# A change to a kernel

A Trainium2 kernel in raw Bass. Each change is traced through the code before it is run; then its result is given, and at the end why.

## The inputs

From the reference program:

~~~python
kernel_name = 'mk_gnn_resnorm_d4_gnn_r8_2f9f11'
~~~

The reference program's inputs, by name, type and shape:

~~~text
x: float32 [12500, 128]
src: int32 [200000]
dst: int32 [200000]
edge_attr_64: float32 [200000, 64]
edge_type_3: int32 [200000]
edge_weight: float32 [200000]
L0_gnn_bn1_gamma: float32 [128]
L0_gnn_bn1_beta: float32 [128]
L0_gnn_bn1_mean: float32 [128]
L0_gnn_bn1_var: float32 [128]
L0_gnn_W1: float32 [128, 128]
L0_gnn_b1: float32 [128]
L0_gnn_bn2_gamma: float32 [256]
L0_gnn_bn2_beta: float32 [256]
L0_gnn_bn2_mean: float32 [256]
L0_gnn_bn2_var: float32 [256]
L0_gnn_W2: float32 [256, 128]
L0_gnn_b2: float32 [128]
L1_gnn_We1: float32 [64, 128]
L1_gnn_be1: float32 [128]
L1_gnn_We2: float32 [128, 128]
L1_gnn_be2: float32 [128]
L1_gnn_Wt: float32 [1, 128]
L1_gnn_bt: float32 [128]
L1_gnn_Wn1: float32 [256, 128]
L1_gnn_bn1: float32 [128]
L1_gnn_Wn2: float32 [128, 128]
L1_gnn_bn2: float32 [128]
L2_gnn_W1: float32 [128, 128]
L2_gnn_b1: float32 [128]
L2_gnn_W2: float32 [128, 128]
L2_gnn_b2: float32 [128]
L3_gnn_Wq: float32 [128, 128]
L3_gnn_Wk: float32 [128, 128]
L3_gnn_Wv: float32 [128, 128]
L3_gnn_attn_lin: float32 [1, 4, 64]
L3_gnn_edge_embed_table: float32 [3, 128]
L3_gnn_Wout: float32 [128, 128]
L3_gnn_bout: float32 [128]
~~~

## The kernel

This version passes the check below. Parts that the changes do not touch are left out, as marked.

~~~python
import concourse.bass as bass
from concourse import mybir
from contextlib import ExitStack
F32, I32, BF16 = mybir.dt.float32, mybir.dt.int32, mybir.dt.bfloat16
ALU = mybir.AluOpType
ACT = mybir.ActivationFunctionType
AX = mybir.AxisListType
N, F, E = 12500, 128, 200000
H, HD, KINDS, EC = 4, 32, 3, 64
NP, NW, WB = 125, 100, 10
NPAIR = NW // (2 * WB)
TE = 128
FULL, REM = E // TE, E % TE
# ... lines 14 to 17 left out
CHT, CHR = FULL // TE, FULL % TE
BP, BC = 112, NT // 112
# ... lines 20 to 23 left out
BN_EPS, LN_EPS, DEN_EPS, MAX_FLOOR, FAR = 1e-3, 1e-5, 1e-10, -100.0, 2.0 ** 100
SLOPE = 0.2
RW = F + 2 * H
TW = F + H + KINDS * H
NACC = 99 * 128
AW = F + 4
NACCS = 4
CLEARS = 9
# ... lines 32 to 34 left out
        self.sem, self.base = sem, 0
    def at(self, n):
        return self.base + n
    def close(self, n):
        self.base += n
class Chain:
    def __init__(self, eng, count, per=0, i=0):
        self.eng, self.count, self.offset, self.n = eng, count, per * i if per else 0, 0
    def link(self, instruction):
        self.n += 1
        instruction.then_inc(self.count.sem, 1)
        self.eng.wait_ge(self.count.sem, self.count.base + self.n + self.offset)
# ... lines 47 to 50 left out
def build(nc, a, out, ctx):
    def sb(name, shape, dt=F32, at=ctx):
        return at.enter_context(nc.sbuf_tensor(name, shape, dt))
    def dram(name, shape):
        return nc.dram_tensor(name, shape, F32, kind="Internal").ap()
    def count(name):
        return Count(ctx.enter_context(nc.semaphore(name)))
    x_state = [dram(f"x_state{n}", [N, F]) for n in range(2)]
    table = [dram(f"table{n}", [N, F]) for n in range(2)]
    table3 = dram("table3", [N, TW])
    runs = dram("runs", [TE * NT, F])
    runs3 = dram("runs3", [TE * NT, RW])
# ... lines 63 to 68 left out
    acc = [dram(f"acc{k}", [NACC, AW]) for k in range(NACCS)]
    kd_edge = dram("kd_edge", [NCH * TE * TE + NP * TE, H])
    kd_rows = dram("kd_rows", [N, H])
    ident = sb("ident", [128, 128])
    iota_run = sb("iota_run", [128, 128])
    ones = sb("ones", [128, 128])
    kd_node = sb("kd_node", [NP, NW, H])
    zeros = sb("zeros", [128, 128])
    eps_ln = sb("eps_ln", [128, 1])
# ... lines 78 to 80 left out
    through = sb("through", [128, NT])
    last_row = sb("last_row", [BP, BC], I32)
    node_row = sb("node_row", [NP, NW + 2 * WB], I32)
    degree = sb("degree", [NP, NW])
    inv_count = sb("inv_count", [NP, NW])
    dinv = sb("dinv", [NP, NW])
# ... lines 87 to 91 left out
    row_buf = sb("row_buf", [NP, 2, WB], I32)
    ps = ctx.enter_context(nc.psum_tensor("ps", [128, 8 * 512], F32))
    def bank(n, k=1):
        return ps[:, n * 512:(n + k) * 512]
    loaded = [count(f"loaded{s}") for s in range(2)]
    stored = [count(f"stored{s}") for s in range(2)]
    tab_stored = [count(f"tab_stored{s}") for s in range(2)]
    gathered = [count(f"gathered{s}") for s in range(4)]
    idx_ready = [count(f"idx_ready{s}") for s in range(4)]
    onehot_ready = [count(f"onehot_ready{s}") for s in range(2)]
    sums_ready = [count(f"sums_ready{s}") for s in range(2)]
    evacuated = [count(f"evacuated{s}") for s in range(2)]
    scattered = [count(f"scattered{k}") for k in range(NACCS)]
# ... lines 105 to 110 stand in the diff
             "variance deviation normed normed_turned normed_turned_out table_product table_out "
# ... lines 112 to 118 stand in the diff
        t = sb("w_" + name, shape)
        mat[name] = t
        loads.append((t, src))
        return t
    loads = []
    for n in ("bn1_gamma", "bn1_beta", "bn1_mean", "bn1_var"):
        weight(n, [F, 1], a["L0_gnn_" + n].rearrange("(p o) -> p o", o=1))
    for n in ("bn2_gamma", "bn2_beta", "bn2_mean", "bn2_var"):
# ... lines 127 to 129 left out
    for n, key in (("b1_rows", "L0_gnn_b1"), ("b2_rows", "L0_gnn_b2"), ("nb1_rows", "L1_gnn_bn1"),
                   ("nb2_rows", "L1_gnn_bn2"), ("gcn_b2_rows", "L2_gnn_b2"), ("bout_rows", "L3_gnn_bout")):
# ... lines 132 to 149 left out
    bn2_scale, bn2_shift = sb("bn2_scale", [F, 2]), sb("bn2_shift", [F, 2])
    score_w = sb("score_w", [F, (2 + KINDS) * H])
# ... lines 152 to 174 left out
        def _(dve):
            nc.vector.memset(edge_i[:, 0, CHT:NCH, :], int(PAD_DST))
            nc.vector.memset(edge_i[:, 1:3, CHT:NCH, :], 0)
        @block.sync
        def _(sp):
            for t, s in loads:
                full = t[:, :] if len(t.shape) == 2 else t[:, :, :]
                sp.dma_start(full, s, allow_slow_non_contiguous=True).then_inc(setup_dma.sem, 16)
            setup_dma.close(16 * len(loads))
            sp.wait_ge(setup_dma.sem, setup_dma.at(0))
    with nc.Block() as block:
        @block.sync
        def _(sp):
            n = 0
            for k, key in enumerate(("dst", "src", "edge_type_3")):
                v = a[key]
                whole, rest = CHT * TE * TE, CHR * TE
# ... lines 192 to 201 left out
        def _(act):
            act.wait_ge(c["dve_setup"].sem, c["dve_setup"].at(2))
            nc.scalar.activation(bn1_scale[:, :], bn1_shift[:, :], ACT.Sqrt)
            nc.scalar.activation(bn2_scale[:, :], bn2_shift[:, :], ACT.Sqrt).then_inc(c["act_setup"].sem, 1)
# ... lines 206 to 233 left out
    with nc.Block() as block:
        @block.vector
        def _(dve):
# ... lines 237 to 253 left out
            for k in range(NCH):
                wide = min(TE, NT - k * TE)
# ... lines 256 to 259 left out
                                          ).then_inc(c["x_turned_out"].sem, 1)
            dve_chain.close(ch.n)
        @block.tensor
        def _(pe):
            pe.wait_ge(c["dve_setup"].sem, c["dve_setup"].at(1))
            for k in range(NCH):
                for j, s in enumerate((edge_f[:, 0, k, :], edge_f[:, 1, k, :], ranks[:, k, :])):
                    n = 3 * k + j
                    if n >= 8:
                        pe.wait_ge(c["x_turned_out"].sem, c["x_turned_out"].at(n - 7))
                    nc.tensor.transpose(bank(n % 8)[:, 0:128], s, ident[:, :]).then_inc(c["pe_setup"].sem, 1)
# ... lines 271 to 325 left out
        def _(sp):
            sp.wait_ge(c["pool_setup"].sem, c["pool_setup"].at(4))
            wide = NACC // 128 // CLEARS
            sp.dma_start(by_run.rearrange("(p a b) f -> p a (b f)", p=128, a=CLEARS),
                         blank[:, 0:wide * F].unsqueeze(1).to_broadcast([128, CLEARS, wide * F])).then_inc(setup_dma.sem, 16)
            setup_dma.close(16)
            sp.wait_ge(setup_dma.sem, setup_dma.at(0))
# ... lines 333 to 340 left out
                pe.wait_ge(c["x_turned_out"].sem, c["x_turned_out"].at(q + 1))
                nc.tensor.matmul(bank(4 + q)[:, 0:WIDE], pick[:, 1, :], rank_T[:, q * WIDE:(q + 1) * WIDE],
                                 start=True, stop=True).then_inc(c["normed_turned"].sem, 1)
# ... lines 344 to 356 left out
                        ins.then_inc(c["x_turned_out"].sem, 1)
            ins.then_inc(c["dve_setup"].sem, 1)
            dve.wait_ge(c["dve_setup"].sem, c["dve_setup"].at(1))
            dve.sem_inc(c["x_turned_out"].sem, 1)
            for q in range(4):
                dve.wait_ge(c["normed_turned"].sem, c["normed_turned"].at(q + 1))
# ... lines 363 to 407 left out
    before = sb("before", [NP, NP], at=work)
# ... lines 409 to 451 left out
            nc.vector.tensor_copy(held[:, :], tmp_n[:, NW - 1:NW]).then_inc(c["x_turned_out"].sem, 1)
            dve.wait_ge(c["x_turned"].sem, c["x_turned"].at(1))
# ... lines 454 to 471 left out
        def _(pe):
            pe.wait_ge(c["pool_setup"].sem, c["pool_setup"].at(1))
            pe.wait_ge(c["x_turned_out"].sem, c["x_turned_out"].at(1))
            nc.tensor.matmul(bank(0)[0:NP, 0:1], before[:, :], held[:, :], start=True, stop=True
                             ).then_inc(c["x_turned"].sem, 1)
# ... lines 477 to 492 left out
        def _(act):
            nc.scalar.activation(dinv[:, :], dinv[:, :], ACT.Sqrt)
# ... lines 495 to 502 left out
    def nodes(t):
        return t.rearrange("(p w) f -> p w f", p=NP)
    def rows(t, wide=F):
        return t[0:NP, :].unsqueeze(1).to_broadcast([NP, WB, wide])
    def by_window(t, i, s):
        return t[:, bass.ds(i * 2 * WB + s * WB, WB)].unsqueeze(2).to_broadcast([NP, WB, F])
    def node_phase(kind, x_in, x_out, tab_in, tab_out, pre_only=False):
        buf = ExitStack()
        wide = RW if kind == "L3" else F
        run_rows = runs3 if kind == "L3" else runs
        xb = sb(kind + "_xb", [NP, 2, WB, F], at=buf)
        agg = sb(kind + "_agg", [NP, 2, WB, wide], at=buf)
        own = sb(kind + "_own", [NP, 2, WB, F], at=buf)
        res = sb(kind + "_res", [NP, WB, F], at=buf)
        nx = sb(kind + "_nx", [NP, 2, WB, F], at=buf)
        stats = sb(kind + "_stats", [NP, WB, 6], at=buf)
        mv = sb(kind + "_mv", [NP, WB, 2], at=buf)
        std = sb(kind + "_std", [NP, WB], at=buf)
        turned = sb(kind + "_turned", [F, 2, WB, NP], at=buf)
        tw = TW if kind == "L2b" else F
        tab = sb(kind + "_tab", [NP, 2, WB, tw], at=buf)
        fac = sb(kind + "_fac", [NP, WB, 3 * H], at=buf) if kind == "L3" else None
        pT = bank(0, 3)[:, 0:WB * 128].rearrange("p (w n) -> p w n", w=WB)
        pM = bank(3, 3)[:, 0:WB * 128].rearrange("p (w n) -> p w n", w=WB)
        pS = bank(6, 1)[:, 0:WB * 20].rearrange("p (w n) -> p w n", w=WB)
        has_agg = kind not in ("pre", "L0")
        parts = sb(kind + "_parts", [NP, 2, NACCS, WB, AW], at=buf) if kind == "L0" else None
        has_x = kind != "L2a"
        has_own = kind in ("L2a", "L2b")
        has_norm = kind in ("L0", "L1", "L2b", "L3")
        has_table = kind != "L3"
        n_loads = 16 * (has_x + has_own + NACCS * (kind == "L0"))
        dve_per = 0
        def window(i, s):
            return bass.ds(i * 2 * WB + s * WB, WB)
        with nc.Block() as block:
# ... lines 539 to 551 left out
                        sp.wait_ge(c["normed"].sem, c["normed"].at(2 * i + s + 1))
                        sp.dma_start(nodes(x_out)[:, window(i, s), :], nx[:, s, :, :]).then_inc(stored[s].sem, 16)
                    if has_table and kind != "pre":
                        sp.wait_ge(c["table_out"].sem, c["table_out"].at(2 * i + s + 1))
# ... lines 556 to 561 left out
                        sp.wait_ge(c["batch_done"].sem, c["batch_done"].at(2 * i + s + 1))
# ... lines 563 to 576 left out
                            pool.wait_ge(c["table_out"].sem, c["table_out"].at(2 * i + s + 1))
# ... lines 578 to 599 left out
                def turn(source, s, ready, n, done):
                    pe.wait_ge(c[ready].sem, c[ready].at(n))
                    for j in range(WB):
                        ins = nc.tensor.transpose(pT[:, j, 0:NP], source[:, s, j, 0:F] if s is not None else source[:, j, 0:F],
                                                  ident[0:NP, 0:NP])
                    ins.then_inc(c[done].sem, 1)
# ... lines 606 to 613 left out
                                pe.wait_ge(c["x_turned_out"].sem, c["x_turned_out"].at(n + 1))
                            elif kind == "L1":
                                pe.wait_ge(c["normed_turned_out"].sem, c["normed_turned_out"].at(n))
# ... lines 617 to 620 left out
                            pe.wait_ge(c["agg_turned_out"].sem, c["agg_turned_out"].at(n + 1))
                        elif kind == "pre":
                            pe.wait_ge(c["x_turned_out"].sem, c["x_turned_out"].at(n + 1))
                        if kind in ("L0", "L1", "L3"):
                            if has_table:
                                pe.wait_ge(c["table_out"].sem, c["table_out"].at(n))
# ... lines 627 to 631 left out
                                    nc.tensor.matmul(pM[0:NP, j, :], turned[:, 0, j, :], m["W2"][:, 0, :], start=True, stop=False)
                                    ins = nc.tensor.matmul(pM[0:NP, j, :], turned[:, 1, j, :], m["W2"][:, 1, :], start=False, stop=True)
                                else:
                                    ins = nc.tensor.matmul(pM[0:NP, j, :], turned[:, 1, j, :], w[:, :], start=True, stop=True)
                            ins.then_inc(c["product"].sem, 1)
                        if has_norm and has_table:
                            turn(nx, s, "normed", n + 1, "normed_turned")
                            pe.wait_ge(c["normed_turned_out"].sem, c["normed_turned_out"].at(n + 1))
# ... lines 640 to 642 left out
                                pe.wait_ge(c["table_out"].sem, c["table_out"].at(n))
                            elif kind in ("L0", "L1"):
                                pe.wait_ge(c["product_out"].sem, c["product_out"].at(n + 1))
                            else:
                                pe.wait_ge(c["table_out"].sem, c["table_out"].at(n))
# ... lines 648 to 653 left out
                            ins.then_inc(c["table_product"].sem, 1)
            @block.scalar
            def _(act):
                with act.Fori(0, NPAIR) as i:
                    for s in range(2):
# ... lines 659 to 661 left out
                            act.wait_ge(c["x_turned"].sem, c["x_turned"].at(n + 1))
                            act.wait_ge(c["table_product"].sem, c["table_product"].at(n))
                            nc.scalar.activation(turned[:, 0, :, :], pT[:, :, 0:NP], ACT.Identity, bias=sh, scale=sc
                                                 ).then_inc(c["x_turned_out"].sem, 1)
                        if kind == "L3":
                            act.wait_ge(c["exponent"].sem, c["exponent"].at(n + 1))
                            nc.scalar.activation(fac[:, :, H:2 * H], fac[:, :, H:2 * H], ACT.Exp).then_inc(c["exponent_out"].sem, 1)
                        if kind not in ("pre", "L2b"):
                            act.wait_ge(c["agg_turned"].sem, c["agg_turned"].at(n + 1))
                            if kind == "L0":
                                nc.scalar.activation(turned[:, 1, :, :], pT[:, :, 0:NP], ACT.Identity, bias=bn2_shift[:, 1:2],
                                                     scale=bn2_scale[:, 1:2]).then_inc(c["agg_turned_out"].sem, 1)
                            elif kind == "L2a":
                                act.wait_ge(c["table_product"].sem, c["table_product"].at(n))
                                nc.scalar.activation(turned[:, 1, :, :], pT[:, :, 0:NP], ACT.Relu, bias=m["gcn_b1"][:, 0:1]
                                                     ).then_inc(c["agg_turned_out"].sem, 1)
                            elif kind in ("L1", "L3"):
                                nc.scalar.activation(turned[:, 1, :, :], pT[:, :, 0:NP], ACT.Copy
                                                     ).then_inc(c["agg_turned_out"].sem, 1)
                        if kind == "L0":
                            act.wait_ge(c["product_out"].sem, c["product_out"].at(n + 1))
                            nc.scalar.activation(res[:, :, :], res[:, :, :], ACT.Gelu).then_inc(c["activated"].sem, 1)
                        if kind == "L2b":
                            act.wait_ge(c["product_out"].sem, c["product_out"].at(n + 1))
# ... lines 686 to 698 left out
            def _(dve):
# ... lines 700 to 704 left out
                with dve.Fori(0, NPAIR) as i:
                    for s in range(2):
# ... lines 707 to 716 left out
                        if kind == "L0":
                            dve.wait_ge(loaded[s].sem, loaded[s].at(n_loads * (i + 1)))
                            dve.sem_inc(pause.sem, 1)
                            whole = parts[:, s, :, :, :].rearrange("p k w f -> p k (w f)")
# ... lines 721 to 754 left out
                        if kind == "L3":
                            top, f, den = fac[:, :, 0:H], fac[:, :, H:2 * H], fac[:, :, 2 * H:3 * H]
                            got_m, got_d = agg[:, s, :, F + H:F + 2 * H], agg[:, s, :, F:F + H]
# ... lines 758 to 764 left out
                            for j in range(WB):
                                hj = agg[:, s, j, 0:F].rearrange("p (h d) -> p h d", h=H)
# ... lines 767 to 788 left out
                        if has_table:
# ... lines 790 to 796 left out
                            if kind == "L0":
                                nc.vector.tensor_tensor(tab[:, s, :, :], pM[0:NP, :, :], rows(m["nb1_rows"]), ALU.add
                                                        ).then_inc(c["table_out"].sem, 1)
                            if kind in ("L1", "L2a"):
                                nc.vector.tensor_tensor(tab[:, s, :, :], pM[0:NP, :, :], by_window(dinv, i, s), ALU.mult
                                                        ).then_inc(c["table_out"].sem, 1)
                            if kind == "L2b":
                                nc.vector.tensor_copy(tab[:, s, :, 0:F], pM[0:NP, :, :])
                                nc.vector.tensor_copy(kd_node[:, window(i, s), :], pS[0:NP, :, (1 + KINDS) * H:(2 + KINDS) * H])
                                nc.vector.tensor_copy(tab[:, s, :, F:TW], pS[0:NP, :, 0:(1 + KINDS) * H]
                                                      ).then_inc(c["table_out"].sem, 1)
                        if has_agg:
                            ahead = bass.ds((i * 2 + 2) * WB + s * WB, WB)
                            nc.vector.tensor_copy(row_buf[:, s, :], node_row[:, ahead]).then_inc(idx_ready[s].sem, 1)
                        dve.sem_inc(c["batch_done"].sem, 1)
# ... lines 812 to 815 left out
        if has_agg or kind == "pre":
            for s in range(2):
                gathered[s].close(16 * WB * NPAIR)
                idx_ready[s].close(NPAIR + has_agg)
        for s in range(2):
            loaded[s].close(n_loads * NPAIR)
            stored[s].close(16 * NPAIR * has_norm)
            tab_stored[s].close(16 * NPAIR * (has_table and kind != "pre"))
        ran = ["batch_done"]
        ran += {"pre": ["x_turned", "x_turned_out", "residual"],
                "L0": ["x_turned", "x_turned_out", "agg_scaled", "agg_turned", "agg_turned_out", "product", "product_out", "activated"],
                "L1": ["agg_turned", "agg_turned_out", "product", "product_out"],
                "L2a": ["agg_scaled", "agg_turned", "agg_turned_out"],
                "L2b": ["product_out", "activated"],
                "L3": ["exponent", "exponent_out", "agg_scaled", "agg_turned", "agg_turned_out", "product", "residual"]}[kind]
        ran += ["variance", "deviation", "normed"] * has_norm + ["normed_turned", "normed_turned_out"] * (has_norm and has_table)
# ... lines 832 to 837 stand in the diff
    def edge_pass(name, tab_in):
        buf = ExitStack()
        got = sb(name + "_got", [TE, 2, HB, F], at=buf)
        onehot = sb(name + "_onehot", [TE, 2, HB, TE], at=buf)
        sums = sb(name + "_sums", [TE, 2, HB, F], at=buf)
        with nc.Block() as block:
            @block.gpsimd
            def _(pool):
                with pool.Fori(0, NPASS) as i:
                    for s in range(2):
                        pool.wait_ge(idx_ready[s].sem, idx_ready[s].at(i + 1))
                        pool.sem_inc(pause.sem, 1)
                        for t in range(HB):
                            nc.gpsimd.indirect_dma_start(got[:, s, t, :], None, tab_in, bass.IndirectOffsetOnAxis(
                                ap=idx_buf[:, s, t:t + 1], axis=0)).then_inc(gathered[s].sem, 16)
            @block.vector
            def _(dve):
                with dve.Fori(0, NPASS) as i:
                    for s in range(2):
                        dve.wait_ge(sums_ready[s].sem, sums_ready[s].at(4 * i))
                        dve.sem_inc(pause.sem, 1)
                        nc.vector.tensor_copy(idx_buf[:, s, :], src_T[:, halves(i, s)]).then_inc(idx_ready[s].sem, 1)
# ... lines 860 to 864 left out
                        ins.then_inc(onehot_ready[s].sem, 1)
            @block.tensor
            def _(pe):
                with pe.Fori(0, NPASS) as i:
                    for s in range(2):
                        pe.wait_ge(onehot_ready[s].sem, onehot_ready[s].at(i + 1))
                        pe.wait_ge(gathered[s].sem, gathered[s].at(16 * HB * (i + 1)))
# ... lines 872 to 888 left out
            def _(sp):
                with sp.Fori(0, NPASS) as i:
                    for s in range(2):
                        sp.wait_ge(evacuated[s].sem, evacuated[s].at(4 * (i + 1)))
                        sp.dma_start(run_view[:, halves(i, s), :], sums[:, s, :, :]).then_inc(stored[s].sem, 16)
                for s in range(2):
                    sp.wait_ge(stored[s].sem, stored[s].at(16 * NPASS))
# ... lines 896 to 940 left out
            def _(sp):
                with sp.Fori(0, NPASS) as i:
                    for s in range(2):
                        sp.wait_ge(sums_ready[s].sem, sums_ready[s].at(HB * i))
                        sp.sem_inc(pause.sem, 1)
                        source_load(sp, i, s)
                        tile_loads(sp, 0, i, s)
# ... lines 948 to 1080 left out
            def _(pool):
                for k in range(BC):
                    nc.gpsimd.indirect_dma_start(lasts[:, k, :], None, runs, bass.IndirectOffsetOnAxis(
                        ap=last_row[:, k:k + 1], axis=0)).then_inc(gathered[0].sem, 16)
            @block.sync
            def _(sp):
                sp.dma_start(firsts[:, :, :], first_rows).then_inc(loaded[0].sem, 16)
                sp.wait_ge(c["residual"].sem, c["residual"].at(1))
                sp.dma_start(first_rows, firsts[:, :, :]).then_inc(stored[0].sem, 16)
                sp.wait_ge(stored[0].sem, stored[0].at(16))
# ... lines 1091 to 1127 left out
    def wait(eng, semaphore, n):
        if not isinstance(n, int) or n > 0:
            eng.wait_ge(semaphore.sem, semaphore.at(n))
# ... lines 1131 to 1142 left out
            def _(dve):
                nc.vector.memset(time_f[:, CHT:NCH, :], 0.0)
# ... lines 1145 to 1411 left out
            def _(pool):
                nc.gpsimd.memset(blank[:, :], 0.0).then_inc(c["pool_setup"].sem, 1)
                nc.gpsimd.iota(spare[:, :], pattern=[[1, NW]], base=NCH * TE * TE, channel_multiplier=NW,
                               allow_small_or_imprecise_dtypes=True).then_inc(c["pool_setup"].sem, 1)
# ... lines 1416 to 1483 left out
            def _(sp):
                sp.dma_start(natural[:, :, :, :], kd_edge[0:NCH * TE * TE, :].rearrange("(c p e) h -> p c e h", p=128, e=TE)
                             ).then_inc(loaded[0].sem, 16)
# ... lines 1487 to 1521 left out
    def attention_pass(kd_T, kind_T):
        buf = ExitStack()
        HT = H * HB
# ... lines 1525 to 1642 left out
                def load(i, s):
                    for h in range(H):
                        sp.dma_start(mark[h * HB:(h + 1) * HB, s, :], starts_d[halves(i, s), :]).then_inc(loaded[s].sem, 16)
# ... lines 1646 to 1669 left out
    def attention_border():
# ... lines 1671 to 1691 left out
        done = c["x_turned_out"]
# ... lines 1693 to 1708 left out
            def _(sp):
                sp.dma_start(firsts[:, :, :], first_rows).then_inc(loaded[0].sem, 16)
                sp.wait_ge(loaded[0].sem, loaded[0].at(16))
# ... lines 1712 to 1716 left out
                def _(pe):
                    for first_bank, wide, f0, _ in pieces:
                        for k in range(BC):
                            ins = nc.tensor.transpose(bank(first_bank + k // 4)[0:wide, (k % 4) * BP:(k % 4 + 1) * BP],
                                                      lasts[:, k, f0:f0 + wide], ident[0:BP, 0:BP])
                        ins.then_inc(c["x_turned"].sem, 1)
                @block.vector
                def _(dve):
                    for n, (first_bank, wide, f0, dest) in enumerate(pieces):
                        dve.wait_ge(c["x_turned"].sem, c["x_turned"].at(n + 1))
                        nc.vector.memset(dest[:, 0:1], 0.0)
                        for k in range(4):
                            w = min(4 * BP, NT - k * 4 * BP)
                            nc.vector.tensor_copy(dest[:, 1 + k * 4 * BP:1 + k * 4 * BP + w], bank(first_bank + k)[0:wide, 0:w])
# ... lines 1731 to 1763 left out
            def _(act):
                act.wait_ge(c["exponent"].sem, c["exponent"].at(1))
                nc.scalar.activation(alpha[:, :], alpha[:, :], ACT.Exp)
                nc.scalar.activation(beta[:, :], beta[:, :], ACT.Exp).then_inc(c["exponent_out"].sem, 1)
            @block.tensor
            def _(pe):
                pe.wait_ge(c["normed"].sem, c["normed"].at(1))
                for k, s_ in enumerate((alpha, beta)):
                    for q in range(4):
                        nc.tensor.matmul(bank(4 * k + q)[:, 0:WIDE], head_of[:, :], s_[:, q * WIDE:(q + 1) * WIDE],
                                         start=True, stop=True).then_inc(c["product"].sem, 1)
        for k, n in (("exponent", 1), ("exponent_out", 1), ("normed", 1), ("product", 8)):
            c[k].close(n)
        with nc.Block() as block:
            @block.tensor
            def _(pe):
                for k in range(BC):
                    nc.tensor.transpose(bank(k // 4)[0:BP, (k % 4) * F:(k % 4 + 1) * F], carried[:, k * BP:(k + 1) * BP], ident[:, :])
                    nc.tensor.transpose(bank(4)[0:BP, k * H:(k + 1) * H], carried_d[:, k * BP:(k + 1) * BP], ident[0:H, 0:H])
                    ins = nc.tensor.transpose(bank(5)[0:BP, k * H:(k + 1) * H], carried_m[:, 1 + k * BP:1 + (k + 1) * BP], ident[0:H, 0:H])
                ins.then_inc(c["x_turned"].sem, 1)
            @block.vector
            def _(dve):
# ... lines 1787 to 1795 left out
                dve.wait_ge(c["exponent_out"].sem, c["exponent_out"].at(1))
# ... lines 1797 to 1800 left out
                for h in range(H):
                    part = slice(h * HD, (h + 1) * HD)
                    wide = lambda t: t[:, :, h:h + 1].to_broadcast([BP, BC, HD])
# ... lines 1804 to 1809 left out
            def _(act):
                act.wait_ge(c["exponent"].sem, c["exponent"].at(1))
                nc.scalar.activation(own_f[:, :, :], own_f[:, :, :], ACT.Exp)
                nc.scalar.activation(carry_f[:, :, :], carry_f[:, :, :], ACT.Exp).then_inc(c["exponent_out"].sem, 1)
            @block.sync
            def _(sp):
                sp.wait_ge(c["residual"].sem, c["residual"].at(1))
                sp.dma_start(first_rows, firsts[:, :, :]).then_inc(stored[0].sem, 16)
                sp.wait_ge(stored[0].sem, stored[0].at(16))
        stored[0].close(16)
        for k in ("x_turned", "exponent", "exponent_out", "residual"):
            c[k].close(1)
        buf.close()
    def show(x_dram):
        with nc.Block() as block:
            @block.sync
            def _(sp):
                sp.dma_start(nodes(out), nodes(x_dram)).then_inc(setup_dma.sem, 16)
                setup_dma.close(16)
# ... lines 1829 to 1840 stand in the diff
    border_pass("B2")
# ... lines 1842 to 1854 stand in the diff
        "L1_gnn_We1 L1_gnn_be1 L1_gnn_We2 L1_gnn_be2 L1_gnn_Wt L1_gnn_bt L1_gnn_Wn1 L1_gnn_bn1 L1_gnn_Wn2 L1_gnn_bn2 "
        "L2_gnn_W1 L2_gnn_b1 L2_gnn_W2 L2_gnn_b2 "
        "L3_gnn_Wq L3_gnn_Wk L3_gnn_Wv L3_gnn_attn_lin L3_gnn_edge_embed_table L3_gnn_Wout L3_gnn_bout").split()
def kernel(**inputs):
    import numpy as np
    import concourse.bacc as bacc
    from concourse.bass_utils import run_bass_kernel_spmd as run
    nc = bacc.Bacc("TRN2", target_bir_lowering=False, num_devices=1)
    arrays = {n: np.ascontiguousarray(inputs[n]) for n in _INS}
    aps = {n: nc.dram_tensor(n, v.shape, mybir.dt.from_np(v.dtype), kind="ExternalInput").ap() for n, v in arrays.items()}
    out = nc.dram_tensor("out", (N, F), F32, kind="ExternalOutput").ap()
    gnn_kernel(nc, aps, out)
    return run(nc, [arrays], core_ids=[0]).results[0]["out"]
~~~

## The check

Each version is built for the chip and then run in the instruction-level simulator with its race detector on. The run must end, and the outputs must be finite and agree with the reference within bounds. A version can fail by a data race, a semaphore race, a deadlock, NaN or inf, wrong values, a read of memory that it has not written, or a refusal by the build. The simulator fills memory that was never written with NaN and refuses most reads of bytes that still belong to an earlier tile.

## Change 1, to the kernel above

~~~diff
--- before.py
+++ after.py
@@ -105,6 +105,7 @@
     window_in = [count(f"window_in{s}") for s in range(2)]
     counts_ready, counts_out, scatter_idx = count("counts_ready"), count("counts_out"), count("scatter_idx")
     dve_chain, act_chain, pool_chain = count("dve_chain"), count("act_chain"), count("pool_chain")
+    stage_chains = count("update_chain"), count("norm_chain")
     pause = count("pause")
     setup_dma = count("setup_dma")
     names = ("agg_scaled x_turned x_turned_out agg_turned agg_turned_out product product_out residual "
@@ -112,7 +113,7 @@
              "ea_turned ea_out gate_ready gate_out hid_ready hid_out ef_ready ef_out z_ready z_out msg_out "
              "pe_setup act_setup dve_setup pool_setup batch_done activated exponent exponent_out").split()
     c = {n: count(n) for n in names}
-    every = [counts_ready, counts_out, scatter_idx, *idx_ready, *onehot_ready, *sums_ready, *evacuated, *c.values()]
+    every = [*stage_chains, counts_ready, counts_out, scatter_idx, *idx_ready, *onehot_ready, *sums_ready, *evacuated, *c.values()]
     mat = {}
     with_cols = {}
     def weight(name, shape, src, pieces=None):
@@ -832,6 +833,325 @@
         ran += ["table_product", "table_out"] * has_table
         for k in ran:
             c[k].close(n)
+    def node_layer(kind, x_in, x_out, tab_in, tab_out):
+        buf = ExitStack()
+        has_agg, has_own = kind != "L0", kind == "L2b"
+        has_product, has_table = kind != "L2b", kind != "L3"
+        wide = RW if kind == "L3" else F
+        run_rows = runs3 if kind == "L3" else runs
+        xb = sb(kind + "_xb", [NP, 2, WB, F], at=buf)
+        agg = sb(kind + "_agg", [NP, 2, WB, wide], at=buf)
+        own = sb(kind + "_own", [NP, 2, WB, F], at=buf) if has_own else None
+        res = sb(kind + "_res", [NP, 2, WB, F], at=buf)
+        nx = sb(kind + "_nx", [NP, 2, WB, F], at=buf)
+        stats = sb(kind + "_stats", [NP, WB, 6], at=buf)
+        mv = sb(kind + "_mv", [NP, WB, 2], at=buf)
+        std = sb(kind + "_std", [NP, WB], at=buf)
+        turned = sb(kind + "_turned", [F, 2, WB, NP], at=buf)
+        tab = sb(kind + "_tab", [NP, 2, WB, TW if kind == "L2b" else F], at=buf) if has_table else None
+        parts = sb(kind + "_parts", [NP, 2, NACCS, WB, AW], at=buf) if kind == "L0" else None
+        shared = sb(kind + "_shared", [NP, WB], at=buf)
+        fac = sb(kind + "_fac", [NP, WB, 3 * H], at=buf)
+        pT = bank(0, 3)[:, 0:WB * 128].rearrange("p (w n) -> p w n", w=WB)
+        pM = bank(3, 3)[:, 0:WB * 128].rearrange("p (w n) -> p w n", w=WB)
+        pS = bank(6, 1)[:, 0:WB * 20].rearrange("p (w n) -> p w n", w=WB)
+        n_loads = 16 * (1 + has_own)
+        LAST = NPAIR - 1
+        update_chain, norm_chain = stage_chains
+        per_update = {"L0": 3, "L1": 1, "L2b": 3, "L3": 5}[kind]
+        per_norm = {"L0": 3, "L1": 2, "L2b": 3, "L3": 2}[kind]
+        def window(i, s):
+            return bass.ds(i * 2 * WB + s * WB, WB)
+        def steps(eng, step):
+            step(0, 0, None, (0, 1))
+            step(0, 1, (0, 0), (1, 0))
+            with eng.Fori(1, LAST) as i:
+                step(i, 0, (i - 1, 1), (i, 1))
+                step(i, 1, (i, 0), (i + 1, 0))
+            step(LAST, 0, (LAST - 1, 1), (LAST, 1))
+            step(LAST, 1, (LAST, 0), None)
+        with nc.Block() as block:
+            @block.sync
+            def _(sp):
+                def load(i, s):
+                    sp.dma_start(xb[:, s, :, :], nodes(x_in)[:, window(i, s), :]).then_inc(loaded[s].sem, 16)
+                    if has_own:
+                        sp.dma_start(own[:, s, :, :], nodes(tab_in)[:, window(i, s), :]).then_inc(loaded[s].sem, 16)
+                def load_parts(i, s):
+                    for k in range(NACCS):
+                        sp.dma_start(parts[:, s, k, :, :], nodes(acc[k][0:N, :])[:, window(i, s), :]
+                                     ).then_inc(window_in[s].sem, 16)
+                def store_table(i, s):
+                    sp.wait_ge(c["table_out"].sem, c["table_out"].at(2 * i + s + 1))
+                    sp.dma_start(nodes(tab_out)[:, window(i, s), :], tab[:, s, :, :]).then_inc(tab_stored[s].sem, 16)
+                def step(i, s, before, after):
+                    n = 2 * i + s
+                    ends = isinstance(i, int) and i == LAST
+                    if kind == "L0" and not ends:
+                        sp.wait_ge(c["agg_scaled"].sem, c["agg_scaled"].at(n + 1))
+                        load_parts(i + 1, s)
+                    if before and has_table:
+                        store_table(*before)
+                    if not ends:
+                        sp.wait_ge(c["batch_done"].sem, c["batch_done"].at(n + 1))
+                        load(i + 1, s)
+                    sp.wait_ge(c["normed"].sem, c["normed"].at(n + 1))
+                    sp.dma_start(nodes(x_out)[:, window(i, s), :], nx[:, s, :, :]).then_inc(stored[s].sem, 16)
+                    if not after and has_table:
+                        store_table(i, s)
+                for s in range(2):
+                    load(0, s)
+                    if kind == "L0":
+                        load_parts(0, s)
+                steps(sp, step)
+                for s in range(2):
+                    sp.wait_ge(stored[s].sem, stored[s].at(16 * NPAIR))
+                    if has_table:
+                        sp.wait_ge(tab_stored[s].sem, tab_stored[s].at(16 * NPAIR))
+            if has_agg:
+                @block.gpsimd
+                def _(pool):
+                    with pool.Fori(0, NPAIR) as i:
+                        for s in range(2):
+                            pool.wait_ge(idx_ready[s].sem, idx_ready[s].at(i + 1))
+                            pool.sem_inc(pause.sem, 1)
+                            for j in range(WB):
+                                nc.gpsimd.indirect_dma_start(
+                                    agg[:, s, j, :], None, run_rows,
+                                    bass.IndirectOffsetOnAxis(ap=row_buf[:, s, j:j + 1], axis=0)
+                                ).then_inc(gathered[s].sem, 16)
+            @block.tensor
+            def _(pe):
+                def turn(source, s, done):
+                    for j in range(WB):
+                        ins = nc.tensor.transpose(pT[:, j, 0:NP], source[:, s, j, 0:F], ident[0:NP, 0:NP])
+                    ins.then_inc(c[done].sem, 1)
+                def update(i, s):
+                    n = 2 * i + s
+                    if kind == "L0":
+                        pe.wait_ge(loaded[s].sem, loaded[s].at(n_loads * (i + 1)))
+                        turn(xb, s, "x_turned")
+                        pe.wait_ge(c["x_turned_out"].sem, c["x_turned_out"].at(n + 1))
+                    if kind == "L1":
+                        pe.wait_ge(gathered[s].sem, gathered[s].at(16 * WB * (i + 1)))
+                    else:
+                        pe.wait_ge(c["agg_scaled"].sem, c["agg_scaled"].at(n + 1))
+                    pe.sem_inc(pause.sem, 1)
+                    turn(agg, s, "agg_turned")
+                    pe.wait_ge(c["agg_turned_out"].sem, c["agg_turned_out"].at(n + 1))
+                    if has_table:
+                        wait(pe, c["table_out"], n - 1)
+                    else:
+                        wait(pe, c["product_out"], n)
+                    pe.sem_inc(pause.sem, 1)
+                    w = {"L0": None, "L1": m["Wn2"], "L3": m["Wout"]}[kind]
+                    for j in range(WB):
+                        if kind == "L0":
+                            nc.tensor.matmul(pM[0:NP, j, :], turned[:, 0, j, :], m["W2"][:, 0, :], start=True, stop=False)
+                            ins = nc.tensor.matmul(pM[0:NP, j, :], turned[:, 1, j, :], m["W2"][:, 1, :], start=False, stop=True)
+                        else:
+                            ins = nc.tensor.matmul(pM[0:NP, j, :], turned[:, 1, j, :], w[:, :], start=True, stop=True)
+                    ins.then_inc(c["product"].sem, 1)
+                def table(i, s, after):
+                    n = 2 * i + s
+                    pe.wait_ge(c["normed"].sem, c["normed"].at(n + 1))
+                    pe.sem_inc(pause.sem, 1)
+                    turn(nx, s, "normed_turned")
+                    pe.wait_ge(c["normed_turned_out"].sem, c["normed_turned_out"].at(n + 1))
+                    if has_product:
+                        pe.wait_ge(c["product_out"].sem, c["product_out"].at(n + 2 if after else n + 1))
+                    else:
+                        wait(pe, c["table_out"], n)
+                    pe.sem_inc(pause.sem, 1)
+                    w = {"L0": m["Wn1"][:, 0, :], "L1": m["gcn_W1"][:, :], "L2b": m["Wv"][:, :]}[kind]
+                    for j in range(WB):
+                        ins = nc.tensor.matmul(pM[0:NP, j, :], turned[:, 0, j, :], w, start=True, stop=True)
+                        if kind == "L2b":
+                            ins = nc.tensor.matmul(pS[0:NP, j, :], turned[:, 0, j, :], score_w[:, :], start=True, stop=True)
+                    ins.then_inc(c["table_product"].sem, 1)
+                def step(i, s, before, after):
+                    if has_product and not before:
+                        update(i, s)
+                    if has_product and after:
+                        update(*after)
+                    if has_table:
+                        table(i, s, after)
+                steps(pe, step)
+            @block.scalar
+            def _(act):
+                def update(i, s):
+                    n = 2 * i + s
+                    if kind == "L3":
+                        act.wait_ge(c["exponent"].sem, c["exponent"].at(n + 1))
+                        nc.scalar.activation(fac[:, :, H:2 * H], fac[:, :, H:2 * H], ACT.Exp).then_inc(c["exponent_out"].sem, 1)
+                    if kind == "L0":
+                        act.wait_ge(c["x_turned"].sem, c["x_turned"].at(n + 1))
+                        nc.scalar.activation(turned[:, 0, :, :], pT[:, :, 0:NP], ACT.Identity, bias=bn2_shift[:, 0:1],
+                                             scale=bn2_scale[:, 0:1]).then_inc(c["x_turned_out"].sem, 1)
+                    act.wait_ge(c["agg_turned"].sem, c["agg_turned"].at(n + 1))
+                    if kind == "L0":
+                        nc.scalar.activation(turned[:, 1, :, :], pT[:, :, 0:NP], ACT.Identity, bias=bn2_shift[:, 1:2],
+                                             scale=bn2_scale[:, 1:2]).then_inc(c["agg_turned_out"].sem, 1)
+                    else:
+                        nc.scalar.activation(turned[:, 1, :, :], pT[:, :, 0:NP], ACT.Copy).then_inc(c["agg_turned_out"].sem, 1)
+                def step(i, s, before, after):
+                    n = 2 * i + s
+                    if has_product and not before:
+                        update(i, s)
+                    if kind in ("L0", "L2b"):
+                        act.wait_ge(c["product_out"].sem, c["product_out"].at(n + 1))
+                        nc.scalar.activation(res[:, s, :, :], res[:, s, :, :], ACT.Gelu if kind == "L0" else ACT.Relu
+                                             ).then_inc(c["activated"].sem, 1)
+                    if has_product and after:
+                        update(*after)
+                    act.wait_ge(c["variance"].sem, c["variance"].at(n + 1))
+                    nc.scalar.activation(std[:, :], mv[:, :, 1], ACT.Sqrt, bias=eps_ln[0:NP, :]).then_inc(c["deviation"].sem, 1)
+                    if has_table:
+                        act.wait_ge(c["normed_turned"].sem, c["normed_turned"].at(n + 1))
+                        nc.scalar.activation(turned[:, 0, :, :], pT[:, :, 0:NP], ACT.Copy).then_inc(c["normed_turned_out"].sem, 1)
+                steps(act, step)
+            @block.vector
+            def _(dve):
+                def next_rows(i, s):
+                    ahead = bass.ds((i * 2 + 2 + s) * WB, WB)
+                    nc.vector.tensor_copy(row_buf[:, s, :], node_row[:, ahead]).then_inc(idx_ready[s].sem, 1)
+                def update(i, s):
+                    n = 2 * i + s
+                    ch = Chain(dve, update_chain, per_update, n)
+                    wait(dve, c["normed"], n - 1)
+                    if has_agg:
+                        dve.wait_ge(gathered[s].sem, gathered[s].at(16 * WB * (i + 1)))
+                        dve.wait_ge(loaded[s].sem, loaded[s].at(n_loads * (i + 1)))
+                    else:
+                        dve.wait_ge(window_in[s].sem, window_in[s].at(16 * NACCS * (i + 1)))
+                    dve.sem_inc(pause.sem, 1)
+                    if kind == "L0":
+                        whole = parts[:, s, :, :, :].rearrange("p k w f -> p k (w f)")
+                        ch.link(nc.vector.tensor_tensor(whole[:, 0:2, :], whole[:, 0:2, :], whole[:, 2:4, :], ALU.add))
+                        ch.link(nc.vector.tensor_tensor(whole[:, 0, :], whole[:, 0, :], whole[:, 1, :], ALU.add))
+                        ch.link(nc.vector.tensor_scalar(shared[:, :], parts[:, s, 0, :, F], 1.0, None, ALU.max))
+                        nc.vector.reciprocal(shared[:, :], shared[:, :]).then_inc(c["exponent"].sem, 1)
+                        dve.wait_ge(c["exponent"].sem, c["exponent"].at(n + 1))
+                        nc.vector.tensor_tensor(agg[:, s, :, :], parts[:, s, 0, :, 0:F],
+                                                shared[:, :].unsqueeze(2).to_broadcast([NP, WB, F]), ALU.mult
+                                                ).then_inc(c["agg_scaled"].sem, 1)
+                    if kind == "L1":
+                        ch.link(nc.vector.tensor_tensor(res[:, s, :, :], by_window(degree, i, s), rows(m["nb2_rows"]), ALU.mult))
+                        nc.vector.scalar_tensor_tensor(res[:, s, :, :], xb[:, s, :, :], 2.0, res[:, s, :, :], ALU.mult, ALU.add
+                                                       ).then_inc(c["batch_done"].sem, 1)
+                    if kind == "L2b":
+                        ch.link(nc.vector.tensor_tensor(res[:, s, :, :], agg[:, s, :, :], own[:, s, :, :], ALU.add))
+                        next_rows(i, s)
+                        ch.link(nc.vector.tensor_tensor(res[:, s, :, :], res[:, s, :, :], by_window(dinv, i, s), ALU.mult))
+                        ch.link(nc.vector.tensor_tensor(res[:, s, :, :], res[:, s, :, :], rows(m["gcn_b2_rows"]), ALU.add))
+                        nc.vector.tensor_tensor(res[:, s, :, :], res[:, s, :, :], xb[:, s, :, :], ALU.add
+                                                ).then_inc(c["product_out"].sem, 1)
+                    if kind == "L3":
+                        top, f, den = fac[:, :, 0:H], fac[:, :, H:2 * H], fac[:, :, 2 * H:3 * H]
+                        got_m, got_d = agg[:, s, :, F + H:F + 2 * H], agg[:, s, :, F:F + H]
+                        ch.link(nc.vector.tensor_scalar(top, got_m, MAX_FLOOR, None, ALU.max))
+                        nc.vector.tensor_tensor(f, got_m, top, ALU.subtract).then_inc(c["exponent"].sem, 1)
+                        nc.vector.tensor_tensor(res[:, s, :, :], xb[:, s, :, :], rows(m["bout_rows"]), ALU.add
+                                                ).then_inc(c["batch_done"].sem, 1)
+                        dve.wait_ge(c["exponent_out"].sem, c["exponent_out"].at(n + 1))
+                        ch.link(nc.vector.tensor_tensor(den, got_d, f, ALU.mult))
+                        ch.link(nc.vector.tensor_scalar_add(den, den, DEN_EPS))
+                        ch.link(nc.vector.reciprocal(den, den))
+                        ch.link(nc.vector.tensor_tensor(f, f, den, ALU.mult))
+                        for j in range(WB):
+                            hj = agg[:, s, j, 0:F].rearrange("p (h d) -> p h d", h=H)
+                            ins = nc.vector.tensor_tensor(hj, hj, fac[:, j, H:2 * H].unsqueeze(2).to_broadcast([NP, H, HD]), ALU.mult)
+                        ins.then_inc(c["agg_scaled"].sem, 1)
+                    assert ch.n == per_update, (kind, ch.n)
+                def add_product(i, s):
+                    n = 2 * i + s
+                    dve.wait_ge(c["product"].sem, c["product"].at(n + 1))
+                    if kind == "L0":
+                        ins = nc.vector.tensor_tensor(res[:, s, :, :], pM[0:NP, :, :], rows(m["b2_rows"]), ALU.add)
+                    else:
+                        if kind == "L1":
+                            dve.wait_ge(c["batch_done"].sem, c["batch_done"].at(n + 1))
+                        dve.sem_inc(pause.sem, 1)
+                        ins = nc.vector.tensor_tensor(res[:, s, :, :], res[:, s, :, :], pM[0:NP, :, :], ALU.add)
+                    ins.then_inc(c["product_out"].sem, 1)
+                    dve.wait_ge(c["product_out"].sem, c["product_out"].at(n + 1))
+                    if has_agg:
+                        next_rows(i, s)
+                def norm(i, s):
+                    n = 2 * i + s
+                    ch = Chain(dve, norm_chain, per_norm, n)
+                    if kind in ("L0", "L2b"):
+                        dve.wait_ge(c["activated"].sem, c["activated"].at(n + 1))
+                        if kind == "L0":
+                            dve.wait_ge(loaded[s].sem, loaded[s].at(n_loads * (i + 1)))
+                        dve.sem_inc(pause.sem, 1)
+                        ch.link(nc.vector.tensor_tensor(res[:, s, :, :], res[:, s, :, :], xb[:, s, :, :], ALU.add))
+                        dve.sem_inc(c["batch_done"].sem, 1)
+                    for j in range(WB):
+                        ins = nc.vector.bn_stats(stats[:, j, :], res[:, s, j, :])
+                    ch.link(ins)
+                    dve.sem_inc(pause.sem, 1)
+                    for j in range(WB):
+                        ins = nc.vector.bn_aggr(mv[:, j, :], stats[:, j, :])
+                    ins.then_inc(c["variance"].sem, 1)
+                    dve.wait_ge(c["deviation"].sem, c["deviation"].at(n + 1))
+                    dve.wait_ge(stored[s].sem, stored[s].at(16 * i))
+                    ch.link(nc.vector.reciprocal(std[:, :], std[:, :]))
+                    for j in range(WB):
+                        ins = nc.vector.tensor_scalar(nx[:, s, j, :], res[:, s, j, :], mv[:, j, 0:1], std[:, j:j + 1],
+                                                      ALU.subtract, ALU.mult)
+                    ins.then_inc(c["normed"].sem, 1)
+                    assert ch.n == per_norm, (kind, ch.n)
+                def table(i, s):
+                    n = 2 * i + s
+                    dve.wait_ge(c["table_product"].sem, c["table_product"].at(n + 1))
+                    dve.wait_ge(tab_stored[s].sem, tab_stored[s].at(16 * i))
+                    if kind == "L0":
+                        ins = nc.vector.tensor_tensor(tab[:, s, :, :], pM[0:NP, :, :], rows(m["nb1_rows"]), ALU.add)
+                    if kind == "L1":
+                        ins = nc.vector.tensor_tensor(tab[:, s, :, :], pM[0:NP, :, :], by_window(dinv, i, s), ALU.mult)
+                    if kind == "L2b":
+                        dve.sem_inc(pause.sem, 1)
+                        nc.vector.tensor_copy(tab[:, s, :, 0:F], pM[0:NP, :, :])
+                        nc.vector.tensor_copy(kd_node[:, window(i, s), :], pS[0:NP, :, (1 + KINDS) * H:(2 + KINDS) * H])
+                        ins = nc.vector.tensor_copy(tab[:, s, :, F:TW], pS[0:NP, :, 0:(1 + KINDS) * H])
+                    ins.then_inc(c["table_out"].sem, 1)
+                def step(i, s, before, after):
+                    if not before:
+                        update(i, s)
+                    if has_product:
+                        add_product(i, s)
+                    if after:
+                        update(*after)
+                    if before and has_table:
+                        table(*before)
+                    norm(i, s)
+                    if not after and has_table:
+                        table(i, s)
+                if has_agg:
+                    for s in range(2):
+                        nc.vector.tensor_copy(row_buf[:, s, :], node_row[:, s * WB:(s + 1) * WB]).then_inc(idx_ready[s].sem, 1)
+                steps(dve, step)
+        buf.close()
+        n = 2 * NPAIR
+        for s in range(2):
+            if has_agg:
+                gathered[s].close(16 * WB * NPAIR)
+                idx_ready[s].close(NPAIR + 1)
+            else:
+                window_in[s].close(16 * NACCS * NPAIR)
+            loaded[s].close(n_loads * NPAIR)
+            stored[s].close(16 * NPAIR)
+            tab_stored[s].close(16 * NPAIR * has_table)
+        ran = ["batch_done", "variance", "deviation", "normed"]
+        ran += {"L0": ["x_turned", "x_turned_out", "agg_scaled", "activated", "exponent"], "L1": [], "L2b": ["activated"],
+                "L3": ["exponent", "exponent_out", "agg_scaled"]}[kind]
+        ran += ["agg_turned", "agg_turned_out", "product"] * has_product + ["product_out"]
+        ran += ["normed_turned", "normed_turned_out", "table_product", "table_out"] * has_table
+        for k in ran:
+            c[k].close(n)
+        update_chain.close(per_update * n)
+        norm_chain.close(per_norm * n)
     run_view = runs.rearrange("(r t) f -> r t f", t=NT)
     def halves(i, s):
         return bass.ds((2 * i + s) * HB, HB)
@@ -1829,12 +2149,12 @@
                 sp.wait_ge(setup_dma.sem, setup_dma.at(0))
     node_phase("pre", a["x"], None, None, None)
     scatter_pass()
-    node_phase("L0", a["x"], x_state[0], None, table[0])
+    node_layer("L0", a["x"], x_state[0], None, table[0])
     if STOP_AFTER == 1:
         return show(x_state[0])
     message_pass(table[0])
     border_pass("B1")
-    node_phase("L1", x_state[0], x_state[1], None, table[0])
+    node_layer("L1", x_state[0], x_state[1], None, table[0])
     if STOP_AFTER == 2:
         return show(x_state[1])
     edge_pass("E2", table[0])
@@ -1842,13 +2162,13 @@
     node_phase("L2a", None, None, table[0], table[1])
     edge_pass("E3", table[1])
     border_pass("B3")
-    node_phase("L2b", x_state[1], x_state[0], table[1], table3)
+    node_layer("L2b", x_state[1], x_state[0], table[1], table3)
     if STOP_AFTER == 3:
         return show(x_state[0])
     attention_pass(*attention_setup())
     att.close()
     attention_border()
-    node_phase("L3", x_state[0], out, None, None)
+    node_layer("L3", x_state[0], out, None, None)
 _INS = ("x src dst edge_attr_64 edge_type_3 edge_weight "
         "L0_gnn_bn1_gamma L0_gnn_bn1_beta L0_gnn_bn1_mean L0_gnn_bn1_var L0_gnn_W1 L0_gnn_b1 "
         "L0_gnn_bn2_gamma L0_gnn_bn2_beta L0_gnn_bn2_mean L0_gnn_bn2_var L0_gnn_W2 L0_gnn_b2 "
~~~

### Trace

1. Inventory.
- Hunk 1 adds two semaphore counts, `update_chain` and `norm_chain`.
- Hunk 2 puts them into `every`.
- Hunk 3 adds `node_layer`: a skewed pipeline over windows n = 2i+s. It uses pT (banks 0-2), pM (banks 3-5) and pS (bank 6), two-slot `res`, new `shared`, and waits with literal n-1, n, n+1 and n+2.
- Hunk 4 calls it for L0, L1, L2b and L3 in place of `node_phase`; "pre" and L2a stay.

2. Space and operands. For L0, `node_phase` held `own` (2·10·128·4 = 10240 bytes) which is now absent, while `res` grows by 5120, `shared` by 40 and `fac` by 480. The peak kind shrinks. L2b grows by about 5.6 KiB, but it has no `parts` (42240 bytes) as L0 has. PSUM operands appear only on PE, ACT and DVE, and each DVE add takes one PSUM input. This closes.

3. Chain counters. `Chain(dve, update_chain, per_update, n)` waits at base + k + per·n. Each call must link exactly `per`. L0 links 3, L1 1, L2b 3, L3 5 (top, den, DEN_EPS, reciprocal, f). Norm links 3 for L0 and L2b (add, stats, reciprocal) and 2 for the others. The asserts agree, and in `node_layer` only DVE increments. Closed.

4. Trip order. `steps` gives n = 0, 1, then Fori pairs from 1 to LAST, then the last pair.
- PE: update 0, update 1, table 0, update 2, table 1, update 3, table 2.
- DVE: update 0, add_product 0, update 1, norm 0; add_product 1, update 2, table 0, norm 1.
- At the end `after` is None, so no update runs past the last window and table(LAST,1) follows norm.

Can L0 deadlock? PE table 0 wants normed ≥ 1 and product_out ≥ 2. DVE reaches norm 0 without table 0, then add_product 1 needs product 2, made by PE update 1 before table 0. ACT does update 0, Gelu 0, update 1, Sqrt 0, turned copy 0, matching. DVE update 2 needs window_in[0] at 128, loaded by SP after agg_scaled ≥ 1. PE update 2 needs table_out ≥ 1, which DVE gives after update 2. No cycle is found.

5. L0 buffers. Are `parts` reloaded while read? `load_parts` waits agg_scaled ≥ n+1, carried by the last reader of that slot. Is `xb` reloaded under PE's transpose? batch_done follows activated, product_out and product, hence x_turned. `nx` is rewritten after `stored[s].at(16 * i)`, and its transpose precedes normed_turned, table_product and DVE table. `tab` waits tab_stored at 16·i. All close.

6. pM in L0. Writers in order: product 0, product 1, table 0, product 2. Product 1 has `wait(pe, c["table_out"], n - 1)` with n = 1, so the argument is 0. The helper reads `if not isinstance(n, int) or n > 0`, so nothing is emitted. Does something else hold product 1 until DVE has read product 0? For L0, PE update 1 first waits agg_scaled ≥ 2. DVE raises that in update(0,1), after add_product(0,0), which itself does `dve.wait_ge(c["product_out"].sem, c["product_out"].at(n + 1))`. That closes it for L0.

7. Later pM turns. Table 0 waits product_out ≥ 2, covering both products. Product 2 waits table_out ≥ 1; table 1 waits product_out ≥ 3; product 3 waits table_out ≥ 2. The middle trips hold for L0 and L1 alike. The last table uses n+1, which is right as no further product exists. Closed.

8. pM in L1, n = 1. The agg_scaled wait is absent here: PE waits `gathered[s].at(16 * WB * (i + 1))`, i.e. gathered[1] ≥ 160. The gathers for slot 1 need idx_ready[1] ≥ 1, incremented by DVE before `steps` begins. So this wait carries nothing about add_product 0.

PE next turns agg[:, 1] into pT and waits agg_turned_out ≥ 2. ACT, for L1, runs update 0 then update 1 with no product_out wait between, since that wait is under `kind in ("L0", "L2b")`. ACT's copy needs only agg_turned ≥ 2 from PE. Again nothing from DVE.

Then `wait(pe, c["table_out"], 0)` emits nothing, and `pe.sem_inc(pause.sem, 1)` orders nothing. The ten matmuls write `pM[0:NP, j, :]`, banks 3-5.

9. The reader. DVE add_product(0,0) waits product ≥ 1 and batch_done ≥ 1, then reads all of `pM[0:NP, :, :]` into `res[:, 0]`. Its product_out increment is first waited on by PE in table 0 (product_out ≥ 2), after product 1. Thus DVE's read of product 0 and PE's write of product 1 touch the same banks and partitions with no path between them. The Trainium skill's PSUM page says a TensorE write and a VectorE read in one bank and quadrant at once raise a collision, and that such pairs must be guarded by semaphore. Every line on the path is printed. Slow gathers might separate the two in time, yet nothing orders them.

10. Remaining places. L3 uses `wait(pe, c["product_out"], n)`: at n = 1 it waits ≥ 1, so pM is guarded, and from n = 1 on also agg_scaled. L2b has no product; its table waits table_out ≥ n, guarding pM and pS. L1 pT: turn 1 follows agg_turned_out ≥ 1. L1 `turned[:, 1]`: ACT's second write waits agg_turned ≥ 2, which PE posts after product 0's matmuls; the TensorE page says matmuls complete in program order. `row_buf` is rewritten after product_out, hence after its gathers. `res` two slots: update 2 waits normed ≥ 1. These close.

11. Weighing. L0 runs first and closes everywhere traced. The first fault is in L1 at window 1: PE's second product overwrites pM banks 3-5 unordered with DVE's add of the first. It is present on every build, since the wait is dropped at Python time, and a race detector should meet it as a PSUM data race before any wrong values are compared. The forecast is a data race.

Verdict before the run: it fails with a data race (chance of passing: 7 in 100).

### Result

The version failed with a data race.

~~~text
PsumBankConflict: PSUM bank conflict (core 0): PE WRITE(ps) and the earlier DVE READ(ps) both use PSUM bank 3, partitions 0-31, and nothing orders them: the earlier instruction is DVE instruction #7943 and engine PE is only synchronized with DVE instructions through #7940.
Prior Instruction I-7223 : DVE TensorTensor out=[dt.float32@L1_res_set:[[2560, 125], [1, 1280]]] in=[dt.float32@L1_res_set:[[2560, 125], [1, 1280]], dt.float32@ps_set+1536:[[4096, 125], [1, 1280]]] op=AluOpType.add  update:S[product_out]++1
Current Instruction I-6854 :  PE Matmult out=[dt.float32@ps_set+1536:[[4096, 125], [1, 128]]] in=[dt.float32@w_Wn2_set:[[128, 128], [1, 128]], dt.float32@L1_turned_set+1250:[[2500, 128], [1, 125]]] start_tensor_calc=True stop_tensor_calc=True tile_size=(128, 128) tile_position=(0, 0) 
~~~

## Trying a fix

Steps 8 and 9 found this. DVE I-7223 is the L1 add into L1_res reading PSUM bank 3, with product_out as its update; PE I-6854 is a Wn2 matmul from L1_turned, while PE knows DVE only through #7940, not #7943. A repair supplies product_out at least n before product n, as L3 does, beside the table wait.

~~~diff
--- before.py
+++ after.py
@@ -942,6 +942,5 @@
                     if has_table:
                         wait(pe, c["table_out"], n - 1)
-                    else:
-                        wait(pe, c["product_out"], n)
+                    wait(pe, c["product_out"], n)
                     pe.sem_inc(pause.sem, 1)
                     w = {"L0": None, "L1": m["Wn2"], "L3": m["Wout"]}[kind]
~~~

Product 1 now waits for product_out at 1, which the flagged add raises, so banks 3 to 5 are ordered. DVE adds product n-1 without needing product n, so no cycle arises; from n = 2 on, table n-2 already waited for that count. No increment or space changes. L3 emits the same wait as before. What remains is a second fault in the later L1 windows, L2b or L3, which the first stop may have hidden. Chance of passing: 80 in 100.

The patched version passed the check.

The run confirms that the `product_out` wait orders the flagged banks and that no second fault showed in the later L1 windows, L2b or L3; the patched version was not run on a chip. The patch cures the fault. It gives up only the overlap of product 1 with the add of product 0, which was the race, and keeps the skewed pipeline. L0 had that order already.

## Why change 1 failed

The rule that decides the case is on the Trainium skill's PSUM page: a TensorE write and a VectorE read in one bank and quadrant need a semaphore between them. Before the change, `pe.wait_ge(c["table_out"].sem, c["table_out"].at(n))` guarded the product, since DVE raises `table_out` for a window after it has read that window's product. The change lowered the count to `n - 1`, which is 0 at n = 1, so `wait` emitted nothing there, and in L1 no other wait of PE covered the add of product 0.

A chip is exposed too (not run): the collision corrupts reads, and product 1 could also overwrite product 0.

The trace in hindsight. The forecast was right, by the true cause. Steps 8 and 9 decided it.

Step 10 is false in "`row_buf` is rewritten after product_out": in L2b `next_rows(i, s)` stands in `update` before the product_out increment, guarded there by the `gathered` wait and the first link. Its conclusion stands.

Step 1 is false in "Hunk 4 calls it for L0, L1, L2b and L3": the diff has five hunks, and the calls for L2b and L3 stand in the fifth.

Step 2's "about 5.6 KiB" is 5120 + 40 + 480 = 5640 bytes, 5.5 KiB.

The patched version passing the check settles the doubts on space, deadlock and the remaining waits as far as the simulator tests them.

To carry over. When a loop is skewed so that work of a later window is issued before an earlier window is finished, check the first trips by hand for a wait whose threshold becomes 0 and is dropped, and ask for each kind which other wait still orders the buffer's reader before its next writer.
